# A change to a kernel

A Trainium2 kernel in raw Bass. Each change is traced through the code before it is run; then its result is given, and at the end why.

## The inputs

From the reference program:

~~~python
kernel_name = 'mk_vit_tower_d2_tok_img768_r4_b35e6d'
~~~

The reference program's inputs, by name, type and shape:

~~~text
x: float32 [16, 96, 96, 3]
L0_tok_W_proj: float32 [768, 192]
L0_tok_b_proj: float32 [192]
L0_tok_cls_token: float32 [1, 1, 192]
L0_tok_pos_embedding: float32 [37, 192]
L0_attn_ln1_g: float32 [192]
L0_attn_ln1_b: float32 [192]
L0_attn_Wq: float32 [192, 192]
L0_attn_bq: float32 [192]
L0_attn_Wk: float32 [192, 16]
L0_attn_bk: float32 [16]
L0_attn_Wv: float32 [192, 16]
L0_attn_bv: float32 [16]
L0_attn_ln2_g: float32 [192]
L0_attn_ln2_b: float32 [192]
L0_attn_Wg: float32 [192, 8]
L0_attn_bg: float32 [8]
L0_attn_W1: float32 [8, 192, 768]
L0_attn_b1: float32 [8, 768]
L0_attn_W2: float32 [8, 768, 192]
L0_attn_b2: float32 [8, 192]
L0_ffn_w1: float32 [192, 96]
L0_ffn_b1: float32 [96]
L0_ffn_w2: float32 [96, 8]
L0_ffn_b2: float32 [8]
L0_ffn_down_w: float32 [8, 192, 256]
L0_ffn_down_b: float32 [8, 256]
L0_ffn_up_w: float32 [8, 256, 192]
L0_ffn_gamma: float32 [192]
L0_ffn_beta: float32 [192]
L1_attn_w_qkv: float32 [192, 576]
L1_attn_w_proj: float32 [192, 192]
L1_attn_b_proj: float32 [192]
L1_attn_temperature: float32 [12, 1, 1]
L1_ffn_slots: float32 [64, 192]
L1_ffn_scale: float32 [64]
L1_ffn_fc1_weight: float32 [64, 192, 768]
L1_ffn_fc1_bias: float32 [64, 768]
L1_ffn_fc2_weight: float32 [64, 768, 192]
L1_ffn_fc2_bias: float32 [64, 192]
L1_ffn_norm_weight: float32 [192]
~~~

## The kernel

This version passes the check below. Parts that the changes do not touch are left out, as marked.

~~~python
from contextlib import ExitStack
import numpy as np
import concourse.bass as bass
from concourse import mybir
F32 = mybir.dt.float32
I32 = mybir.dt.int32
ALU = mybir.AluOpType
ACT = mybir.ActivationFunctionType
X = mybir.AxisListType.X
B, IMG, PATCH, CH = 16, 96, 16, 3
D = 192
KH = D // 2
KQ = D // 3
S = (IMG // PATCH) ** 2 + 1
NTOK = B * S
IPT = 3
TR = IPT * S
TT = -(-B // IPT)
NPAD = TR * TT
LAST = NTOK - (TT - 1) * TR
NH = NTOK // 2
HEADS, HD = 12, 16
HH = HEADS // 2
HW = HH * S
NE = 8
FF = 768
FT = FF // 128
DZ = 256
ZT = DZ // 128
SLOTS = 64
GS = 8
NG = SLOTS // GS
QP = GS // 2
# ... lines 34 to 39 left out
RT = 64
UNITS = (NTOK - 1) // RT
UR = 2 * RT
HOME = UNITS * RT
EARLY = 2
KA, KB = 128, D - 128
LEVELS = -(-(NTOK - RT) // RT)
# ... lines 47 to 59 left out
        lo, hi = CONSTS[name]
# ... lines 61 to 91 left out
def bcast(ap, axis, n):
    ap = ap.unsqueeze(axis)
    shape = list(ap.shape)
    shape[axis] = n
    return ap.broadcast_to(shape)
def vit_tower(nc, w, consts, out):
    with ExitStack() as ctx:
# ... lines 99 to 101 left out
        def sem(name):
            if name not in sems:
                sems[name] = ctx.enter_context(nc.semaphore(name))
            return sems[name]
        ps = ctx.enter_context(nc.psum_tensor("ps", [128, 8, 512], F32))
        fc1 = sb("fc1", [128, 2, QP * 3 * FF])
        fc2 = sb("fc2", [128, 2, GS * FT * D])
        fc1v = fc1[:, :, :].rearrange("p u (q c f) -> p u q c f", q=QP, c=3)
        fc2v = fc2[:, :, :].rearrange("p u (s m d) -> p u s m d", s=GS, m=FT)
        wa, wb = fc1[:, 1, :], fc2[:, 1, :]
        at = [0, 0]
        def carve(which, parts, n):
            lo = at[which]
            at[which] = lo + n
            assert at[which] <= QP * 3 * FF
            return (wa, wb)[which][0:parts, lo:lo + n]
        w1_cols = fc1[:, :, :].rearrange("p u n -> p (u n)")[:, 0:NE * 2 * FF]
        w1r = w1_cols.rearrange("p (e k f) -> p e k f", e=NE, k=2)
        w2_cols = fc2[:, 0, :]
        w2r = w2_cols.rearrange("p (e m d) -> p e m d", e=NE, m=FT)
        at[0] = NE * 2 * FF - QP * 3 * FF
        wproj = carve(0, 128, KT * D).rearrange("p (k d) -> p k d", k=KT)
        downr = carve(0, 128, 2 * 3 * DZ).rearrange("p (u c f) -> p u c f", u=2, c=3)
        upr = carve(0, 128, 2 * ZT * D).rearrange("p (u j d) -> p u j d", u=2, j=ZT)
        xin = carve(1, B * WP, PATCH * IMG * CH).rearrange("p (r v c) -> p r v c", r=PATCH, v=WP)
        patT = carve(1, 128, KT * B * 36).rearrange("p (k n) -> p k n", k=KT)
        at[1] = 0
        rep = carve(1, TR, IPT * TR).rearrange("p (r n) -> p r n", r=IPT)
        kblk = carve(1, KH, 2 * 2 * 2 * HW).rearrange("p (u c i n) -> p u c i n", u=2, c=2, i=2)
        vblk = carve(1, TR, 2 * 2 * 4 * 51).rearrange("p (u n c) -> p u n c", u=2, c=51)
        qT = carve(1, KH, 2 * NPAD).rearrange("p (c n) -> p c n", c=2)
        kT = carve(1, KH, 2 * NPAD).rearrange("p (c n) -> p c n", c=2)
        ob = carve(1, 128, 2 * D).rearrange("p (u d) -> p u d", u=2)
        at[1] = 0
        hT = carve(1, 128, (ZT + 1) * NPAD).rearrange("p (m n) -> p m n", m=ZT + 1)
        ohT = carve(1, 128, NPAD)
        xs = carve(1, UR, UNITS * D).rearrange("p (u d) -> p u d", u=UNITS)
        xk = carve(1, 128, 2 * 2 * UR).rearrange("p (v k n) -> p v k n", v=2, k=2)
        hs = carve(1, UR, FF)
        hk = carve(1, 128, FT * UR).rearrange("p (m n) -> p m n", m=FT)
        ys = carve(1, UR, UNITS * D).rearrange("p (u d) -> p u d", u=UNITS)
        zeros = carve(1, UR, D)
        krot, ktmp, kq = (carve(0, TR, TT * HD).rearrange("p (t d) -> p t d", t=TT) for _ in range(3))
        order = carve(1, TR, NCONST - NKEEP)
        before, ones = order[:, 0:TR], order[:, TR:2 * TR]
        level, tile_number = order[:, 2 * TR:2 * TR + LEVELS], order[0:1, 2 * TR + LEVELS:2 * TR + LEVELS + UNITS]
# ... lines 148 to 154 stand in the diff
        prow = carve(0, TR, TT * NE).rearrange("p (t e) -> p t e", t=TT)
        row_sum = carve(0, TR, TT)
        row_home = carve(0, TR, TT)
        row_place = carve(0, TR, TT)
        hot = carve(0, TR, EARLY * TT * UR).rearrange("p (v t n) -> p v t n", v=EARLY, t=TT)
        places = order[:, 2 * TR + LEVELS + UNITS:2 * TR + LEVELS + UNITS + EARLY * UR].rearrange("p (v n) -> p v n", v=EARLY)
        zT = (hT[:, 0:ZT, :], xs.rearrange("p u d -> p (u d)")[:, 0:ZT * NPAD].rearrange("p (m n) -> p m n", m=ZT))
        rT = hT[0:KH, ZT, :]
        cst = sb("cst", [128, NKEEP])
        def const(name, parts=128):
            lo, hi = CONSTS[name]
            return cst[0:parts, lo:hi]
        ident = const("ident")
# ... lines 168 to 187 left out
        m6 = sb("m6", [TR, 4, TT])
        sst = sb("sst", [SLOTS, 12])
        place = sb("place", [TR, TT], I32)
        tile_expert = sb("tile_expert", [1, UNITS], I32)
        xsorted = nc.dram_tensor("xsorted", (UNITS * UR, D), F32).ap()
        ysorted = nc.dram_tensor("ysorted", (HOME + NE * RT, D), F32).ap()
# ... lines 194 to 234 left out
        oh = share(TR, TT, NE)
# ... lines 236 to 241 left out
        comb = share(TR, TT, SLOTS)
        yg = share(128, 2, 3, QP, 32)
        hid = share(128, FF)
        hidT = share(128, FT, 2, 128)
        yslot = share(128, D)
        xe = share(TR, TT, GS, B)
        cmT = share(128, NPAD)
        mxd = share(SLOTS, 2, B)
        mxc = share(TR, 2, TT)
        disp = cmT[0:SLOTS, :]
        def load(eng, dst, src, name):
            eng.dma_start(dst, src).then_inc(sem(name), 16)
        def rowb(v, n):
            return v.unsqueeze(0).broadcast_to([n, v.shape[0]])
        w2d = w["L0_attn_W2"].rearrange("e (p m) d -> p e m d", m=FT)
        downd = w["L0_ffn_down_w"].rearrange("e (c p) f -> e p c f", c=3)
        upd = w["L0_ffn_up_w"].rearrange("e (p j) d -> e p j d", j=ZT)
        downbd = w["L0_ffn_down_b"].rearrange("e (p j) -> e p j", j=ZT)
        fc1d = w["L1_ffn_fc1_weight"].rearrange("(g q two) (p c) f -> g q (two p) (c f)", q=QP, two=2, c=3)
        fc1t = w["L1_ffn_fc1_weight"].rearrange("(g q two) (p c) f -> g c (two p) q f", q=QP, two=2, c=3)
        fc2d = w["L1_ffn_fc2_weight"].rearrange("(g s) (p m) d -> g s p (m d)", s=GS, m=FT)
# ... lines 263 to 265 left out
        def expert_loads(sp, lo, hi):
            wide = w["L0_attn_W1"][lo:hi].rearrange("e k f -> k e f")
            load(sp, w1r[:, lo:hi, 0], wide[0:KA], "ld_moe")
            load(sp, w1r[0:KB, lo:hi, 1], wide[KA:D], "ld_moe")
        def down_load(sp, u, e):
            for n in range(2):
                load(sp, downr[KQ * n:KQ * n + KQ, u], downd[e], f"ld_down_{u}")
            load(sp, downb[:, u], downbd[e], f"ld_down_{u}")
        def up_load(sp, u, e):
            load(sp, upr[:, u], upd[e], f"ld_up_{u}")
        def fc1_load(sp, u, q, g):
            load(sp, fc1[:, u, q * 3 * FF:(q + 1) * 3 * FF], fc1d[g, q], f"ld_fc1_{u}")
        def fc1_third(sp, u, c, g, q0=0, q1=QP):
            load(sp, fc1v[:, u, q0:q1, c, :], fc1t[g, c][:, q0:q1, :], f"ld_fc1_{u}")
        def fc2_load(sp, u, g, lo=0, hi=GS):
            for i in range(lo, hi):
                par, slot = i // QP, i % QP * 2 + i // QP
                load(sp, fc2[:, u, slot * FT * D:(slot + 1) * FT * D], fc2d[g, slot], f"ld_fc2_{u}_{par}")
# ... lines 284 to 289 stand in the diff
            load(sp, fb1[0:GS, u], fb1d[g], f"ld_fb1_{u}")
        def bias2_load(sp, u, g):
            load(sp, fb2[0:GS, u], fb2d[g], f"ld_fb2_{u}")
        patches = fc1[0:B * WP, 0, 0:WP * PDIM].rearrange("p (v f) -> p v f", v=WP)
# ... lines 294 to 302 left out
        def emb_in(m, n):
            return ps[0:KH, 4 + 2 * m + n, 0:288].rearrange("p (x b y) -> p b y x", x=3, b=B)
        def hid_out(k, par):
            return hidT[:, 3 * k:3 * k + 3, par, :].rearrange("p m (q two b) -> p m q two b", q=QP, two=2)[:, :, :, par, :]
        def hid_in(k, par):
            return ps[:, 3 + k, 0:384].rearrange("p (m q two b) -> p m q two b", m=3, q=QP, two=2)[:, :, :, par, :]
        NORM = {n: i for i, n in enumerate(("ln1", "ln2", "ffn", "ln3", "tok"))}
        ROOT = {n: i for i, n in enumerate(("ln1", "in0", "ln2", "slots", "ffn", "u", "ln3", "tok0", "tok"))}
        VARIANCE = {n: i for i, n in enumerate(("in0", "ln2", "slots", "ffn", "u", "ln3", "tok0"))}
        VARIANCE["ln1"] = VARIANCE["in0"]
        TURN = {n: i for i, n in enumerate(("ln1", "ln2", "ffn", "ln3", "tok"))}
        PAIRS = B // 2
# ... lines 315 to 319 left out
        def _(sp):
            load(sp, cst[:, :], consts[:, 0:NKEEP], "ld_cst")
            xd = w["x"].rearrange("b (v r) x c -> (b v) r (x c)", v=WP)
            for k in range(4):
                load(sp, xin[:, 4 * k:4 * k + 4].rearrange("p r v c -> p r (v c)"), xd[:, 4 * k:4 * k + 4], f"ld_x{k}")
                if k == 0:
                    load(sp, wproj[:], w["L0_tok_W_proj"].rearrange("(k p) d -> p k d", p=128), "ld_wproj")
            for i, n in enumerate(("ln1_g", "ln1_b", "ln2_g", "ln2_b")):
                for k in range(2):
                    load(sp, lnv[:, i, k:k + 1], w[f"L0_attn_{n}"][KH * k:KH * k + KH].unsqueeze(1), "ld_ln")
# ... lines 330 to 370 left out
            for lo, hi, name in ((EARLY, EARLY + 1, "ld_xs_first"), (EARLY + 1, UNITS, "ld_xs_rest")):
                for u in range(2):
                    load(sp, xs[RT * u:RT * u + RT, lo:hi],
                         xsorted[HOME * u:HOME * u + HOME].rearrange("(k p) d -> p k d", p=RT)[:, lo:hi], name)
# ... lines 375 to 380 left out
            for p in range(UNITS):
                sp.wait_ge(sem("y_out"), p + 1)
                for u in range(2 if p < NE else 1):
                    load(sp, ysorted[HOME * u + RT * p:HOME * u + RT * p + RT], ys[RT * u:RT * u + RT, p], "st_sorted")
# ... lines 385 to 389 left out
            for q in range(QP):
# ... lines 391 to 393 left out
            for q in range(QP):
# ... lines 395 to 397 left out
            sp.wait_ge(sem("tp"), 3 * TURN["tok"] + 3)
            load(sp, ht_rows[:, :], fc1d[NG - 1, QP - 1], "ld_extra")
# ... lines 400 to 404 left out
            def refill(u, g, last=False):
                sp.wait_ge(sem("fc1_used"), g * 3 + 6)
                bias1_load(sp, u, g + 2)
                for q in range(QP - (last and u == 1)):
                    fc1_load(sp, u, q, g + 2)
# ... lines 410 to 415 stand in the diff
            sp.wait_ge(sem("fc1_used"), 4)
            bias1_load(sp, 0, 2)
            fc1_third(sp, 0, 0, 2)
# ... lines 419 to 421 left out
            for q0 in (0, QP // 2):
                fc1_third(sp, 0, 2, 2, q0, q0 + QP // 2)
# ... lines 424 to 426 left out
            refill(1, 1)
            with sp.Fori(1, NG // 2 - 2) as g2:
                for u in range(2):
# ... lines 430 to 435 stand in the diff
            for j in range(TT // 2):
                sp.wait_ge(sem("out_ready"), j + 1)
                n = 2 if j < TT // 2 - 1 else 1
                to = rows[2 * j * TR:(2 * j + n) * TR].rearrange("(t p) d -> p t d", p=TR)
                load(sp, to[0:even], h[0:even, 2 * j:2 * j + n, :], "stored")
                load(sp, to[even:TR], h[even:TR, 2 * j:2 * j + n, :], "stored")
            load(sp, rows[full:NTOK], h[0:LAST, TT - 1, :], "stored")
            sp.wait_ge(sem("stored"), 16 * (2 * (TT // 2) + 1))
        def embed(pe, mm, k):
            for v in range(2):
                pe.wait_ge(sem(f"patches_copied{v}"), k + 1)
            for m in range(2):
                for n in range(2):
                    ins = mm(ps[0:KH, 4 + 2 * m + n, 0:288], wproj[:, k, KH * m:KH * m + KH],
# ... lines 450 to 453 left out
        def _(pe):
            idn = ident
            def mm(o, l, r, start=True, stop=True, **k):
                return pe.matmul(o, l, r, start=start, stop=stop, **k)
            def keep_clock(bank, n):
                for _ in range(n):
                    mm(ps[:, bank, 0:384], ident, cst[:, 0:384])
            def to_features(name, src):
                for j in range(TT // 2):
                    for i in range(2):
                        tt = 2 * j + i
                        pe.wait_ge(sem("rows"), TT * NORM[name] + tt + 1)
# ... lines 466 to 553 left out
            for k in range(KT):
# ... lines 555 to 565 left out
                if k >= 1:
                    embed(pe, mm, k - 1)
            embed(pe, mm, KT - 1)
# ... lines 569 to 575 left out
            keep_clock(7, 5)
# ... lines 577 to 579 left out
            for tt in range(TT):
                pe.wait_ge(sem("cols"), 3 * TURN["ln1"] + tt // 2 + 1)
                for k in range(2):
                    ins = mm(ps[0:TR, 3 + tt // 2, W3 * (tt % 2):W3 * (tt % 2) + W3],
# ... lines 584 to 586 left out
            keep_clock(7, 18)
            to_features("ln2", t)
            pe.wait_ge(sem("ld_small"), 16 * N_SMALL)
            for tt in range(TT):
                pe.wait_ge(sem("cols"), 3 * TURN["ln2"] + tt // 2 + 1)
                for k in range(2):
                    ins = mm(ps[0:TR, 6, NE * tt:NE * tt + NE], xT[:, k, TR * tt:TR * tt + TR], wg0[:, k, :],
                             k == 0, k == 1)
# ... lines 595 to 602 stand in the diff
            def pick(p):
                pe.wait_ge(sem("hot"), p + 1)
                if p >= 1:
                    pe.wait_ge(sem("xk"), p)
                for k in range(2):
                    n = (KA, KB)[k]
                    for tt in range(TT):
                        ins = mm(ps[0:n, 7, UR * k:UR * k + UR], t[:, tt, KA * k:KA * k + n], hot[:, p, tt, :],
                                 tt == 0, tt == TT - 1)
                ins.then_inc(sem("x_tp"), 1)
            def x_transposes(p):
                if p == EARLY:
                    pe.wait_ge(sem("ld_xs_first"), 32)
                if p == EARLY + 1:
                    pe.wait_ge(sem("ld_xs_rest"), 32)
                if p >= 1:
                    pe.wait_ge(sem("xk"), p)
                for k in range(2):
                    ins = pe.transpose(ps[0:(KA, KB)[k], 7, UR * k:UR * k + UR], xs[:, p, KA * k:KA * k + (KA, KB)[k]], idn)
                ins.then_inc(sem("x_tp"), 1)
            def up(p):
# ... lines 624 to 626 left out
                for n in range(2):
                    for k in range(2):
                        rows = (KA, KB + 1)[k]
                        ins = mm(ps[0:RT, n, 0:384], xk[0:rows, p % 2, k, 0:RT],
                                 w1_cols[0:rows, bass.ds(extra[p] * (2 * FF) + (FF * k + 384 * n), 384)], k == 0, k == 1)
                        if p < NE:
                            ins = mm(ps[RT:UR, n, 0:384], xk[0:rows, p % 2, k, RT:UR],
                                     w1r[0:rows, p, k, 384 * n:384 * n + 384], k == 0, k == 1)
                    ins.then_inc(sem("up_mm"), 1)
            def h_transposes(p):
                pe.wait_ge(sem("gelu"), 2 * p + 2)
                for n in range(2):
                    for m in range(3):
                        ins = pe.transpose(ps[:, 4 + n, 128 * m:128 * m + 128], hs[:, 3 * n + m:FF:FT], idn)
                    ins.then_inc(sem("h_tp"), 1)
            def down(p):
# ... lines 643 to 646 left out
                for m in range(FT):
                    ins = mm(ps[0:RT, 6, 0:D], hk[:, m, 0:RT],
                             w2_cols[:, bass.ds(extra[p] * (FT * D) + D * m, D)], m == 0, m == FT - 1)
                    if p < NE:
                        ins = mm(ps[RT:UR, 6, 0:D], hk[:, m, RT:UR], w2r[:, p, m, :], m == 0, m == FT - 1)
                ins.then_inc(sem("moe_y_mm"), 1)
            keep_clock(4, 5)
# ... lines 654 to 661 left out
            for p in range(UNITS):
                h_transposes(p)
                if p == 0:
# ... lines 665 to 675 stand in the diff
            ins.then_inc(sem("ohT_tp"), 1)
            pe.wait_ge(sem("ohT"), 2)
            pe.wait_ge(sem("ld_b2"), 16)
            for tt in range(TT):
                ins = mm(ps[0:TR, tt // 2, D * (tt % 2):D * (tt % 2) + D], ohT[:, TR * tt:TR * tt + TR], b2pad[:])
            ins.then_inc(sem("b2_mm"), 1)
            pe.wait_ge(sem("slots_rows"), 1)
            for c in range(2):
# ... lines 684 to 690 stand in the diff
                for i in range(2):
                    tt = 2 * j + i
                    pe.wait_ge(sem("rows"), TT * NORM["ffn"] + tt + 1)
# ... lines 694 to 698 left out
            pe.wait_ge(sem("cols"), 3 * TURN["ffn"] + 3)
            for c in range(3):
                for n in range(2):
# ... lines 702 to 712 stand in the diff
                                     x64[KQ * n:KQ * n + KQ, c, :], c == 0, c == 2)
                            if c == 2:
                                ins.then_inc(sem("ffn_z_mm"), 1)
            def expert_pair(e2, last):
                for u in range(2):
                    e = e2 * 2 + u
                    if not (last and u):
                        hidden(1 - u, e2 + u, e * 4 + 4)
                    pe.wait_ge(sem("ffn_z"), e * 4 + 4)
                    pe.wait_ge(sem(f"ld_up_{u}"), e2 * 16 + 16)
                    for tt in range(TT):
                        if tt >= 2:
                            pe.wait_ge(sem("ffn_y"), e * TT + tt)
                        else:
                            pe.wait_ge(sem("ffn_y"), e * TT + 1)
                        for j in range(ZT):
# ... lines 729 to 739 stand in the diff
            keep_clock(7, 11)
            to_features("ln3", t)
            pe.wait_ge(sem("cols"), 3 * TURN["ln3"] + 2)
            keys_queries(0, (0, 1))
            for tt in range(TT):
                pe.wait_ge(sem("cols"), 3 * TURN["ln3"] + tt // 2 + 1)
                for k in range(2):
                    ins = mm(ps[0:TR, 4 + tt // 2, D * (tt % 2):D * (tt % 2) + D], xT[:, k, TR * tt:TR * tt + TR],
# ... lines 748 to 754 left out
            for j in range(3):
                ins = mm(ps[0:TR, 5 + j, 0:2 * D], idn[0:TR, 0:TR],
                         h[:, 2 * j:2 * j + 2, :].rearrange("p a b -> p (a b)"), True, False, skip_group_check=True)
                if j < 2:
                    ins.then_inc(sem(("cm_tp", "fc1_used")[j]), (1, 3)[j])
            keep_clock(3, 5)
            to_features("tok", t)
            pe.wait_ge(sem("slT"), 1)
            for n in range(2):
                pe.wait_ge(sem("cols"), 3 * TURN["tok"] + n + 2)
                for k in range(2):
                    ins = mm(ps[SLOTS * n:SLOTS * n + SLOTS, n, 0:NH], slT[:, k, 0:SLOTS], xT[:, k, NH * n:NH * n + NH], k == 0, k == 1)
                ins.then_inc(sem("disp_mm"), 1)
            pe.wait_ge(sem("logits"), 2)
# ... lines 769 to 772 left out
            sel = const("sel")
            def hidden_bias(u, loads):
                pe.wait_ge(sem(f"ld_fb1_{u}"), loads)
                for n in range(2):
                    mm(ps[:, n, 0:384], sel, fb1[:, u, 384 * n:384 * n + 384], True, False, skip_group_check=True)
# ... lines 778 to 784 left out
            for c in range(3):
                for tt in range(TT):
                    n = IPT if tt < TT - 1 else 1
                    if c == 0:
                        pe.wait_ge(sem("dm"), tt // 2 + 1)
                    for par in range(2):
# ... lines 791 to 806 stand in the diff
                                ins = mm(ps[32 * q:32 * q + 32, n, 0:384], yg[:, u, c, q, :],
                                         weights[:, c, 384 * n:384 * n + 384], False, c == 2,
# ... lines 809 to 814 stand in the diff
                    ins.then_inc(sem("cm_tp"), 1)
                    pe.wait_ge(sem("hid"), g * 2 + 2)
                    pe.wait_ge(sem("cmT"), g * 2 + 2)
                    for m in range(FT):
                        ins = pe.transpose(ps[:, 3 + m // 3, 128 * (m % 3):128 * (m % 3) + 128], hid[:, m:FF:FT], idn)
                        if m % 3 == 2:
                            ins.then_inc(sem("hidT_tp"), 1)
                    pe.wait_ge(sem(f"ld_fb2_{u}"), g2 * 16 + 16)
                    mm(ps[:, 2, 0:D], sel, fb2[:, u], True, False, skip_group_check=True)
                    pe.wait_ge(sem("hidT"), g * 4 + 4)
                    for par in range(2):
# ... lines 826 to 831 stand in the diff
                                ins = mm(ps[32 * q:32 * q + 32, 2, 0:D], hidT[:, m, par, 32 * q:32 * q + 32],
                                         weights[:, m, :], False, m == FT - 1 and par == 1, skip_group_check=True)
                    ins.then_inc(sem("fc2_used"), 1)
                    if not (last and u):
                        hidden_bias(1 - u, (g2 + u) * 16 + 16)
                    pe.wait_ge(sem("yslot"), g + 1)
                    for tt in range(TT):
                        ins = mm(ps[0:TR, 5 + tt // 2, D * (tt % 2):D * (tt % 2) + D], cmT[:, TR * tt:TR * tt + TR],
                                 yslot[:], False, False, skip_group_check=True)
                        if last and u and tt % 2:
                            ins.then_inc(sem("combined"), 1)
            with pe.Fori(0, NG // 2 - 1) as g2:
                group_pair(g2, False)
            group_pair(NG // 2 - 1, True)
# ... lines 846 to 853 left out
        def _(dve):
            step = Steps(dve, "dve_step")
            def stats(src, done=0):
                for half in HALVES:
                    ins = None
                    for tt in half:
# ... lines 860 to 863 left out
                    for tt in half:
                        ins = dve.bn_aggr(mv[:, tt, :], st[:, tt, :])
                    ins.then_inc(sem("var"), 1)
            def normalise(name, src, dst, done=0, r=None):
                r = rs if r is None else r
                stats(src, done)
                for i, half in enumerate(HALVES):
                    dve.wait_ge(sem("var"), 2 * VARIANCE[name] + i + 1)
                    dve.wait_ge(sem("rstd"), 2 * ROOT[name] + i + 1)
                    for tt in half:
                        dve.tensor_scalar(dst[:, tt, :], src[:, tt, :], mv[:, tt, 0:1], r[:, tt:tt + 1],
                                          ALU.subtract, ALU.mult).then_inc(sem("rows"), 1)
                dve.wait_ge(sem("rows"), TT * NORM[name] + TT)
            def attention():
                def before(j):
# ... lines 879 to 887 left out
                def after(j):
# ... lines 889 to 940 left out
            half = HD // 2
# ... lines 942 to 945 left out
            dve.tensor_tensor(ktmp[:, :, 0:half], k0[:, :, half:HD], table("sin", 0, half), ALU.mult)
            step(dve.tensor_tensor(ktmp[:, :, half:HD], k0[:, :, 0:half], table("sin", half, HD), ALU.mult))
# ... lines 948 to 950 left out
            dve.tensor_tensor(kq[:, :, 0:half], kq[:, :, 0:half], ktmp[:, :, half:HD], ALU.add)
            step(dve.tensor_tensor(kq[:, :, half:HD], kq[:, :, half:HD], ktmp[:, :, 0:half], ALU.add))
            q4 = heads(t[:], HEADS)
            step(dve.tensor_tensor(q4, heads(qkv[:, :, 0:D], HEADS), bcast(kq, 2, HEADS), ALU.mult))
            step(dve.tensor_reduce(s0[:, 0], q4, X, ALU.add))
# ... lines 956 to 958 left out
            step(dve.tensor_scalar(s0[:, 1], s0[:, 0], float(HEADS), None, ALU.mult))
            step(dve.reciprocal(s0[:, 1], s0[:, 1]))
            step(dve.scalar_tensor_tensor(out=s0[:, 0], in0=s0[:, 0], scalar=float(HEADS), in1=s0[:, 1],
# ... lines 962 to 976 left out
            first_max(lg, oh[:])
            dve.tensor_scalar(oh[:, TT - 1, :], oh[:, TT - 1, :], const("valid", TR), None, ALU.mult)\
                .then_inc(sem("onehot"), 1)
            dve.wait_ge(sem("onehot"), 1)
            dve.wait_ge(sem("ld_order"), 16)
            step(dve.tensor_tensor(prow, oh[:], bcast(home, 1, TT), ALU.mult))
            step(dve.tensor_reduce(row_home, prow, X, ALU.add))
# ... lines 984 to 1006 stand in the diff
            dve.tensor_scalar(tile_expert[:], owned, float(NE - 1), None, ALU.min)\
                .then_inc(sem("tile_expert"), 1)
            step(dve.tensor_reduce(row_sum, prow, X, ALU.add))
            dve.tensor_tensor(place[:], row_sum, row_home, ALU.add).then_inc(sem("place"), 1)
            step(dve.tensor_tensor(row_place, row_sum, row_home, ALU.add))
            for p in range(EARLY):
                dve.tensor_tensor(hot[:, p], bcast(places[:, p], 1, TT), bcast(row_place, 2, UR), ALU.is_equal)\
                    .then_inc(sem("hot"), 1)
            step(dve.tensor_tensor(dmask[:], bcast(const("eye"), 1, HEADS), bcast(temp[:], 2, S), ALU.mult))
            step(dve.tensor_scalar(dmask[:], dmask[:], -1.0, 1.0, ALU.mult, ALU.add))
            for p in range(UNITS):
# ... lines 1018 to 1021 left out
            def expert_pair(e2, last):
                for u in range(2):
                    e = e2 * 2 + u
# ... lines 1025 to 1028 left out
                    for tt in range(TT):
# ... lines 1030 to 1033 left out
                        if last and u and tt:
# ... lines 1035 to 1065 left out
            dve.tensor_tensor(lg[:], lg[:], bcast(m6[:, 0, :], 2, NE), ALU.subtract).then_inc(sem("router_sub"), 1)
# ... lines 1067 to 1082 left out
            dve.tensor_tensor(gate[:], oh[:], bcast(m6[:, 1, :], 2, NE), ALU.mult).then_inc(sem("ffn_y"), 1)
# ... lines 1084 to 1118 left out
            for i, half in enumerate(HALVES):
                dve.wait_ge(sem("rstd"), 2 * ROOT["tok"] + i + 1)
                lo, hi = half[0], half[-1] + 1
                step(dve.scalar_tensor_tensor(out=rs3[:, lo:hi], in0=rs2[:, lo:hi], scalar=1e5, in1=m6[:, 3, lo:hi],
                                              op0=ALU.mult, op1=ALU.min))
                for tt in half:
                    dve.tensor_scalar(t[:, tt, :], a[:, tt, :], rs3[:, tt:tt + 1], None, ALU.mult)\
                        .then_inc(sem("rows"), 1)
            dve.wait_ge(sem("rows"), TT * NORM["tok"] + TT)
# ... lines 1128 to 1131 left out
            dve.wait_ge(sem("soft_zero"), 1)
            def by_image(ap):
                return ap.rearrange("p (b s) -> p b s", s=S)
            for n in range(2):
                dve.wait_ge(sem("logits"), n + 1)
                ins = dve.tensor_reduce(mxd[:, 0, 8 * n:8 * n + 8], by_image(hid[0:SLOTS, NH * n:NH * n + NH]), X, ALU.max)
# ... lines 1138 to 1144 left out
            step(dve.tensor_reduce(mxc[:, 0, :], cps, X, ALU.max))
            dve.wait_ge(sem("disp_exp"), 1)
            dd = by_image(disp[:, 0:NTOK])
            step(dve.tensor_reduce(mxd[:, 0, :], dd, X, ALU.add))
            step(dve.reciprocal(mxd[:, 1, :], mxd[:, 0, :]))
            dve.tensor_tensor(dd, dd, bcast(mxd[:, 1, :], 2, S), ALU.mult).then_inc(sem("disp"), 1)
            dve.tensor_tensor(comb[:], cps, bcast(mxc[:, 0, :], 2, SLOTS), ALU.subtract).then_inc(sem("comb_sub"), 1)
            dve.wait_ge(sem("disp_tp"), 1)
            for j in range(TT // 2):
                tiles = slice(2 * j, 2 * j + 2)
                dve.tensor_tensor(dmt[:, tiles],
                                  bcast(ps[0:TR, 4, 0:TT * SLOTS].rearrange("p (t s) -> p t s", t=TT)[:, tiles], 2, IPT),
                                  bcast(bcast(const("vmask", TR), 1, 2), 3, SLOTS), ALU.mult).then_inc(sem("dm"), 1)
            dve.wait_ge(sem("comb_exp"), 1)
            step(dve.tensor_reduce(mxc[:, 0, :], comb[:], X, ALU.add))
            step(dve.reciprocal(mxc[:, 1, :], mxc[:, 0, :]))
            dve.tensor_tensor(comb[:], comb[:], bcast(mxc[:, 1, :], 2, SLOTS), ALU.mult).then_inc(sem("comb"), 1)
# ... lines 1162 to 1168 stand in the diff
                dve.wait_ge(sem("hidT_tp"), g * 2 + 1)
                for par in range(2):
                    dve.tensor_copy(hid_out(0, par), hid_in(0, par)).then_inc(sem("hidT"), 1)
# ... lines 1172 to 1179 left out
        def _(act):
# ... lines 1181 to 1198 left out
            def attention():
                def values(j):
# ... lines 1201 to 1203 left out
                    for x in range(IPT):
                        ins = act.activation(
                            vblk[:, j % 2, :, 17 * x:17 * x + HD],
                            ps[0:TR, 7, 0:2 * D].rearrange("p (g n) -> p g n", g=8)[:, :, HD * x:HD * x + HD],
                            ACT.Identity, scale=const("vmask", TR)[:, x:x + 1])
# ... lines 1209 to 1249 left out
            for tt in range(TT):
                ins = act.activation(a[:, tt, :], h[:, tt, :], ACT.Identity, scale=rs[:, tt:tt + 1],
                                     bias=m6[:, 1, tt:tt + 1])
            ins.then_inc(sem("s0_exp"), 1)
# ... lines 1254 to 1259 stand in the diff
                    act.wait_ge(sem("up_mm"), 2 * p - 2)
                for k in range(2):
                    n = (KA, KB)[k]
                    ins = act.activation(xk[0:n, p % 2, k, :], ps[0:n, 7, UR * k:UR * k + UR], ACT.Identity,
                                         scale=lnx[0:n, 0, k:k + 1], bias=lnx[0:n, 1, k:k + 1])
# ... lines 1265 to 1279 stand in the diff
            for j in range(TT // 2):
                act.wait_ge(sem("tp"), 3 * TURN["ffn"] + j + 1)
                for n in range(2):
# ... lines 1283 to 1285 left out
                    at_, to = lo - 2 * TR * j, lo - NH * n
                    act.activation(x64[KQ * n:KQ * n + KQ, 0:2, to:to + hi - lo],
                                   ps[0:KQ, j, 0:4 * TR].rearrange("p (c n) -> p c n", c=2)[:, :, at_:at_ + hi - lo],
                                   ACT.Copy)
                    ins = act.activation(x64[KQ * n:KQ * n + KQ, 2, to:to + hi - lo],
                                         ps[0:KQ, 3 + j, at_:at_ + hi - lo], ACT.Copy)
                ins.then_inc(sem("cols"), 1)
            act.wait_ge(sem("router_mm"), 1)
            for n in range(2):
                act.activation(rT[:, NH * n:NH * n + NH], ps[0:KH, 6 + n, 0:NH], ACT.Gelu, bias=b1s[:, 0:1])\
                    .then_inc(sem("router_h"), 1)
            def hidden(u, e2, e):
                act.wait_ge(sem(f"ld_down_{u}"), e2 * 48 + 48)
                for q in range(2 * ZT):
                    act.wait_ge(sem("ffn_z_mm"), e * 4 + (q + 1))
                    act.activation(zT[u][:, q // 2, NH * (q % 2):NH * (q % 2) + NH], ps[:, q, 0:NH], ACT.Gelu,
                                   bias=downb[:, u, q // 2:q // 2 + 1]).then_inc(sem("ffn_z"), 1)
            hidden(0, 0, 0)
            act.wait_ge(sem("router_sub"), 1)
            act.activation(lg[:], lg[:], ACT.Exp).then_inc(sem("router_exp"), 1)
            with act.Fori(0, NE // 2 - 1) as e2:
                hidden(1, e2, e2 * 2 + 1)
                hidden(0, e2 + 1, e2 * 2 + 2)
            hidden(1, NE // 2 - 1, NE - 1)
# ... lines 1310 to 1312 left out
            for tt in range(TT):
                act.wait_ge(sem("centred"), tt + 1)
                act.activation(t[:, tt, :], a[:, tt, :], ACT.Square, accum_out=m6[:, 2, tt:tt + 1])\
                    .then_inc(sem("squares"), 1)
            columns("tok")
            act.wait_ge(sem("soft_zero"), 1)
            for n in range(2):
                act.wait_ge(sem("disp_mm"), n + 1)
                act.activation(hid[0:SLOTS, NH * n:NH * n + NH], ps[SLOTS * n:SLOTS * n + SLOTS, n, 0:NH], ACT.Copy)\
                    .then_inc(sem("logits"), 1)
            act.wait_ge(sem("disp_sub"), 1)
            act.activation(disp[:, 0:NTOK], disp[:, 0:NTOK], ACT.Exp).then_inc(sem("disp_exp"), 1)
            act.wait_ge(sem("comb_sub"), 1)
            act.activation(comb[:], comb[:], ACT.Exp).then_inc(sem("comb_exp"), 1)
# ... lines 1327 to 1333 stand in the diff
                    act.activation(hid[:, 384 * n:384 * n + 384], ps[:, n, 0:384], ACT.Gelu).then_inc(sem("hid"), 1)
                act.wait_ge(sem("cm_tp"), g + 2)
                act.activation(cmT[:, 3 * TR:NPAD], ps[:, 4, 0:3 * TR], ACT.Copy).then_inc(sem("cmT"), 1)
                act.wait_ge(sem("hidT_tp"), g * 2 + 2)
                for par in range(2):
                    act.activation(hid_out(1, par), hid_in(1, par), ACT.Copy).then_inc(sem("hidT"), 1)
        @block.gpsimd
        def _(pool):
            step = Steps(pool, "pool_step")
            def root(out_, factors, name):
                for i, half in enumerate(HALVES):
                    lo, hi = half[0], half[-1] + 1
# ... lines 1346 to 1349 left out
                    pool.tensor_tensor(out_[:, lo:hi], ve[:, lo:hi], const("mhalf", TR)[:, lo:hi], ALU.pow)\
                        .then_inc(sem("rstd"), 1)
            def slots_root():
                pool.wait_ge(sem("var"), 2 * VARIANCE["slots"] + 2)
                step(pool.tensor_scalar(sst[:, 11:12], sst[:, 9:10], float(D), None, ALU.mult))
                step(pool.tensor_tensor(sst[:, 10:11], sst[:, 11:12], const("mhalf", SLOTS)[:, 0:1], ALU.pow))
                pool.tensor_scalar(sst[:, 10:11], sst[:, 10:11], 1e5, None, ALU.min).then_inc(sem("rstd"), 2)
            def keys():
                for j in range(B // 2):
                    pool.wait_ge(sem("qk1"), 2 if j < B // 4 else 6)
                    if j >= 2:
                        pool.wait_ge(sem("s_mm"), j - 1)
                    for i in range(2):
                        b = 2 * j + i
                        for c in range(2):
                            ins = pool.tensor_tensor(kblk[:, j % 2, c, i, :].rearrange("p (x n) -> p x n", x=HH),
                                                     bcast(kT[:, c, S * b:S * b + S], 1, HH),
                                                     bcast(const("kmask", KH), 2, S), ALU.mult)
# ... lines 1368 to 1372 left out
            pool.memset(fb2[:], 0.0).then_inc(sem("pads_zero"), 1)
            pool.wait_ge(sem("ld_cst"), 16)
            twice = (1.0 + LN_EPS, LN_EPS * LN_EPS, ALU.mult, ALU.add)
# ... lines 1376 to 1382 stand in the diff
            pool.memset(hT[:, :, NTOK:NPAD], 0.0).then_inc(sem("h_pads"), 1)
            root(rs, plus, "ln2")
            slots_root()
# ... lines 1386 to 1391 left out
            pool.wait_ge(sem("st_sorted"), 16 * (UNITS + NE))
# ... lines 1393 to 1400 left out
            pool.tensor_copy(vblk[:].rearrange("p u n (x c) -> p (u n) x c", x=IPT)[:, :, :, HD],
                             bcast(const("vmask", TR), 1, 16)).then_inc(sem("v_ones"), 1)
            pool.tensor_copy(rep.rearrange("p r (x n) -> p r x n", x=IPT),
                             bcast(const("ident", TR)[:, 0:TR].rearrange("p (r n) -> p r n", r=IPT), 2, IPT))\
                .then_inc(sem("rep"), 1)
            keys()
            root(rs2, twice, "tok0")
            for half in HALVES:
                lo, hi = half[0], half[-1] + 1
# ... lines 1410 to 1430 stand in the diff
                                                 bcast(comb[:, tt, bass.ds(g * GS, GS)], 2, B),
                                                 bcast(const("bmask", TR)[:, B * tt:B * tt + B], 1, GS), ALU.mult)
                    ins.then_inc(sem("xe"), 1)
# ... lines 1434 to 1440 left out
def kernel(**inputs):
# ... lines 1442 to 1452 left out
    out = nc.dram_tensor("out", (B, S, D), F32, kind="ExternalOutput").ap()
# ... lines 1454 to 1456 left out
~~~

## The check

Each version is built for the chip and then run in the instruction-level simulator with its race detector on. The run must end, and the outputs must be finite and agree with the reference within bounds. A version can fail by a data race, a semaphore race, a deadlock, NaN or inf, wrong values, a read of memory that it has not written, or a refusal by the build. The simulator fills memory that was never written with NaN and refuses most reads of bytes that still belong to an earlier tile.

## Change 1, to the kernel above

~~~diff
--- before.py
+++ after.py
@@ -148,7 +148,7 @@
         home, shift = order[:, NCONST - NKEEP - 2 * NE:NCONST - NKEEP - NE], order[:, NCONST - NKEEP - NE:]
         count = carve(0, TR, NE * LEVELS).rearrange("p (e l) -> p e l", e=NE)
         ntile = carve(0, TR, 4 * NE).rearrange("p (n e) -> p n e", n=4)
-        run = carve(0, TR, (TT + 1) * NE).rearrange("p (t e) -> p t e", t=TT + 1)
+        total = carve(0, TR, NE)
         below = carve(0, TR, NE * NE).rearrange("p (a b) -> p a b", a=NE)
         owner = carve(0, 1, UNITS * NE).rearrange("p (t e) -> p t e", t=UNITS)
         owned = carve(0, 1, UNITS)
@@ -284,6 +284,7 @@
         fc1x = ht_rows[:, :].rearrange("p (c f) -> p c f", c=3)
         fc2x = {slot: rows[:, 0:FT * D].rearrange("p (m d) -> p m d", m=FT)
                 for slot, rows in ((GS - 2, xT_rows), (GS - 1, a_rows), (GS - 3, dmt_rows))}
+        HF = FT * D // 2
         def fc2x_load(sp, slot):
             load(sp, fc2x[slot].rearrange("p m d -> p (m d)"), fc2d[NG - 2, slot], "ld_extra")
         def bias1_load(sp, u, g):
@@ -410,6 +411,8 @@
                 sp.wait_ge(sem("fc2_used"), g + 1)
                 bias2_load(sp, u, g + 2)
                 for par in range(2):
+                    if last and u and par:
+                        break
                     for q in range(QP):
                         if not (last and u == 0 and 2 * q + par in fc2x):
                             fc2_load(sp, u, g + 2, par * QP + q, par * QP + q + 1)
@@ -430,6 +433,11 @@
                     refill(u, g2 * 2 + u)
             for u in range(2):
                 refill(u, NG - 4 + u, True)
+            for lo in (0, HF):
+                for q in range(QP):
+                    at_ = (2 * q + 1) * FT * D + lo
+                    load(sp, fc2[:, 1, at_:at_ + HF], fc2d[NG - 1, 2 * q + 1][:, lo:lo + HF],
+                         "ld_fc2_end" if lo else "ld_fc2_1_1")
             full = (TT - 1) * TR
             rows = out.rearrange("b s d -> (b s) d")
             even = 96
@@ -595,8 +603,12 @@
             ins.then_inc(sem("gate_mm"), 1)
             pe.wait_ge(sem("ld_order"), 16)
             pe.wait_ge(sem("onehot"), 1)
-            mm(ps[0:TR, 5, 0:TT * NE], ones, oh[:].rearrange("p t e -> p (t e)")).then_inc(sem("total_mm"), 1)
-            ins = mm(ps[0:TR, 6, TT * NE:2 * TT * NE], before, oh[:].rearrange("p t e -> p (t e)"))
+            onehot = oh[:].rearrange("p t e -> p (t e)")
+            mm(ps[0:TR, 5, 0:TT * NE], ones, onehot).then_inc(sem("total_mm"), 1)
+            ins = mm(ps[0:TR, 6, TT * NE:2 * TT * NE], before, onehot, True, True, skip_group_check=True)
+            for back in range(1, TT):
+                ins = mm(ps[0:TR, 6, (TT + back) * NE:2 * TT * NE], ones, onehot[:, 0:(TT - back) * NE], False,
+                         True, skip_group_check=True)
             ins.then_inc(sem("count_mm"), 1)
             def expert_of(p):
                 return pe.value_load(tile_expert[0:1, p:p + 1], min_val=0, max_val=NE - 1)
@@ -665,11 +677,13 @@
                     extra += [expert_of(6), expert_of(7)]
                 if p == 1:
                     extra += [expert_of(8)]
-                if p + 2 < UNITS:
+                if 1 <= p < UNITS - 2:
                     x_transposes(p + 2)
                 if p + 1 < UNITS:
                     up(p + 1)
                 down(p)
+                if p == 0:
+                    x_transposes(EARLY)
             for tt in range(TT):
                 ins = pe.transpose(ps[0:NE, 7 if tt < 4 else 3, TR * (tt % 4):TR * (tt % 4) + TR], oh[:, tt, :],
                                    idn[0:TR, 0:TR])
@@ -684,7 +698,7 @@
                 ins = pe.transpose(ps[0:KH, 7, SLOTS * c:SLOTS * c + SLOTS], slots[:, KH * c:KH * c + KH],
                                    idn[0:SLOTS, 0:SLOTS])
             ins.then_inc(sem("slots_tp"), 1)
-            keep_clock(4, 17)
+            keep_clock(4, 21)
             pe.wait_ge(sem("b2_added"), 1)
             pe.wait_ge(sem("slT"), 1)
             for j in range(TT // 2):
@@ -702,11 +716,11 @@
                     ins = mm(ps[0:KH, 6 + n, 0:NH], w1s[KQ * n:KQ * n + KQ, c, :], x64[KQ * n:KQ * n + KQ, c, :],
                              c == 0, c == 2)
             ins.then_inc(sem("router_mm"), 1)
-            def hidden(u, e2, after):
+            def hidden(u, e2, after, parts=range(ZT)):
                 pe.wait_ge(sem(f"ld_down_{u}"), e2 * 48 + 48)
                 if after is not None:
                     pe.wait_ge(sem("ffn_z"), after)
-                for j in range(ZT):
+                for j in parts:
                     for c in range(3):
                         for n in range(2):
                             ins = mm(ps[:, 2 * j + n, 0:NH], downr[KQ * n:KQ * n + KQ, u, c, j:DZ:ZT],
@@ -729,11 +743,12 @@
                             ins = mm(ps[0:TR, 4 + tt % 2, 0:D], zT[u][:, j, TR * tt:TR * tt + TR], upr[:, u, j, :],
                                      j == 0, j == ZT - 1)
                         ins.then_inc(sem("ffn_y_mm"), 1)
-            hidden(0, 0, None)
+            hidden(0, 0, None, (0,))
             pe.wait_ge(sem("router_h"), 2)
             for tt in range(TT):
                 ins = mm(ps[0:TR, 6, NE * tt:NE * tt + NE], rT[:, TR * tt:TR * tt + TR], w2s[:])
             ins.then_inc(sem("logits_mm"), 1)
+            hidden(0, 0, None, (1,))
             with pe.Fori(0, NE // 2 - 1) as e2:
                 expert_pair(e2, False)
             expert_pair(NE // 2 - 1, True)
@@ -791,16 +806,15 @@
                         ins = mm(ps[64 * par:64 * par + 64, 2 + c, 96 * tt:96 * tt + 32 * n],
                                  a[:, tt, c:D:3], dmt[:, tt, 0:n, par:SLOTS:2])
                 ins.then_inc(sem("y_mm"), 1)
-            pe.wait_ge(sem("y_copied"), 6)
             def group_pair(g2, last):
                 for u in range(2):
                     g = g2 * 2 + u
-                    pe.wait_ge(sem("yg"), g + 1)
                     first_elsewhere, second_elsewhere = last and u == 1, last and u == 0
                     pe.wait_ge(sem(f"ld_fc1_{u}"), g2 * 16 * QP + 16 * (QP - first_elsewhere))
                     if second_elsewhere:
                         pe.wait_ge(sem("ld_extra"), 16 * (1 + len(fc2x)))
                     for c in range(3):
+                        pe.wait_ge(sem("yg"), g2 * 6 + (u * 3 + c + 1))
                         for n in range(2):
                             for q in range(QP):
                                 weights = fc1x if first_elsewhere and q == QP - 1 else fc1v[:, u, q]
@@ -809,6 +823,8 @@
                                          skip_group_check=True)
                         ins.then_inc(sem("fc1_used"), 1)
                     pe.wait_ge(sem("xe"), g + 1)
+                    for half in range(2):
+                        pe.wait_ge(sem(f"y_copied{half}"), 3)
                     for tt in range(TT):
                         ins = pe.transpose(ps[:, 3 + tt // 3, TR * (tt % 3):TR * (tt % 3) + TR],
                                            xe[:, tt].rearrange("p s b -> p (s b)"), idn[0:TR, 0:TR])
@@ -826,6 +842,8 @@
                         own = QP - sum(slot % 2 == par for slot in fc2x) if second_elsewhere else QP
                         pe.wait_ge(sem(f"ld_fc2_{u}_{par}"), g2 * 16 * QP + 16 * own)
                         for m in range(FT):
+                            if last and u and par and m == FT // 2:
+                                pe.wait_ge(sem("ld_fc2_end"), 16 * QP)
                             for q in range(QP):
                                 slot = 2 * q + par
                                 weights = fc2x[slot] if second_elsewhere and slot in fc2x else fc2v[:, u, slot]
@@ -984,23 +1002,20 @@
             step(dve.scalar_tensor_tensor(out=row_home[:, TT - 1:TT], in0=row_home[:, TT - 1:TT], scalar=-1.0,
                                           in1=const("valid", TR), op0=ALU.add, op1=ALU.add))
             dve.wait_ge(sem("total_mm"), 1)
-            step(dve.tensor_copy(run[:, 1:TT + 1], ps[0:TR, 5, 0:TT * NE].rearrange("p (t e) -> p t e", t=TT)))
-            for tt in range(2, TT + 1):
-                step(dve.tensor_tensor(run[:, tt], run[:, tt], run[:, tt - 1], ALU.add))
-            step(dve.tensor_tensor(count, bcast(run[:, TT], 2, LEVELS), bcast(level, 1, NE), ALU.is_gt))
+            step(dve.tensor_reduce(total, ps[0:TR, 5, 0:TT * NE].rearrange("p (t e) -> p e t", t=TT), X, ALU.add))
+            step(dve.tensor_tensor(count, bcast(total, 2, LEVELS), bcast(level, 1, NE), ALU.is_gt))
             step(dve.tensor_reduce(ntile[:, 0, :], count, X, ALU.add))
             step(dve.tensor_tensor(below, bcast(ntile[:, 0, :], 1, NE),
                                    const("lower", TR).rearrange("p (a b) -> p a b", a=NE), ALU.mult))
             step(dve.tensor_reduce(ntile[:, 1, :], below, X, ALU.add))
             dve.tensor_tensor(ntile[:, 2, :], ntile[:, 0, :], ntile[:, 1, :], ALU.add)
-            dve.scalar_tensor_tensor(out=ntile[:, 3, :], in0=ntile[:, 1, :], scalar=float(RT), in1=shift,
-                                     op0=ALU.mult, op1=ALU.add)
+            step(dve.scalar_tensor_tensor(out=ntile[:, 3, :], in0=ntile[:, 1, :], scalar=float(RT), in1=shift,
+                                          op0=ALU.mult, op1=ALU.add))
             dve.wait_ge(sem("count_mm"), 1)
-            step(dve.tensor_tensor(run[:, 0:TT], run[:, 0:TT],
-                                   ps[0:TR, 6, TT * NE:2 * TT * NE].rearrange("p (t e) -> p t e", t=TT), ALU.add))
-            step(dve.scalar_tensor_tensor(out=prow, in0=run[:, 0:TT], scalar=float(RT),
-                                          in1=bcast(ntile[:, 3, :], 1, TT), op0=ALU.is_ge, op1=ALU.mult))
-            step(dve.tensor_tensor(prow, prow, run[:, 0:TT], ALU.add))
+            rank = ps[0:TR, 6, TT * NE:2 * TT * NE].rearrange("p (t e) -> p t e", t=TT)
+            step(dve.scalar_tensor_tensor(out=prow, in0=rank, scalar=float(RT), in1=bcast(ntile[:, 3, :], 1, TT),
+                                          op0=ALU.is_ge, op1=ALU.mult))
+            step(dve.tensor_tensor(prow, prow, rank, ALU.add))
             dve.tensor_tensor(owner, bcast(tile_number, 2, NE), bcast(ntile[0:1, 2, :], 1, UNITS), ALU.is_ge)
             step(dve.tensor_tensor(prow, prow, oh[:], ALU.mult))
             step(dve.tensor_reduce(owned, owner, X, ALU.add))
@@ -1162,7 +1177,7 @@
             for c in range(3):
                 dve.wait_ge(sem("y_mm"), c + 1)
                 dve.tensor_copy(ycmp[0:64, c], ps[0:64, 2 + c, :].rearrange("p (b j) -> p j b", b=B))\
-                    .then_inc(sem("y_copied"), 1)
+                    .then_inc(sem("y_copied0"), 1)
             with dve.Fori(0, NG) as g:
                 dve.wait_ge(sem("cm_tp"), g + 2)
                 dve.tensor_copy(cmT[:, 0:3 * TR], ps[:, 3, 0:3 * TR]).then_inc(sem("cmT"), 1)
@@ -1254,6 +1269,7 @@
             act.wait_ge(sem("s0_sub"), 1)
             act.activation(s0[:, 0], s0[:, 0], ACT.Exp, scale=HD ** -0.5).then_inc(sem("s0_exp"), 1)
             columns("ln2", 2)
+            act.activation(m6[0:1, 3, 0:1], ident[0:1, 0:1], ACT.Gelu)
             def x_features(p):
                 act.wait_ge(sem("x_tp"), p + 1)
                 if p >= 2:
@@ -1265,15 +1281,25 @@
                 ins.then_inc(sem("xk"), 1)
             act.wait_ge(sem("xk_ones"), 1)
             act.wait_ge(sem("ld_lnx"), 64)
-            x_features(0)
-            x_features(1)
-            for p in range(UNITS):
+            def gelus(p):
                 for n in range(2):
                     act.wait_ge(sem("up_mm"), 2 * p + n + 1)
                     act.activation(hs[:, 384 * n:384 * n + 384], ps[:, n, 0:384], ACT.Gelu).then_inc(sem("gelu"), 1)
+            def hidden_columns(p):
                 act.wait_ge(sem("h_tp"), 2 * p + 1)
                 act.activation(hk[:, 0:3, :].rearrange("p m n -> p (m n)"), ps[:, 4, 0:384], ACT.Copy)\
                     .then_inc(sem("hk0"), 1)
+            x_features(0)
+            gelus(0)
+            x_features(1)
+            hidden_columns(0)
+            gelus(1)
+            x_features(2)
+            hidden_columns(1)
+            x_features(3)
+            for p in range(2, UNITS):
+                gelus(p)
+                hidden_columns(p)
                 if p + 2 < UNITS:
                     x_features(p + 2)
             act.wait_ge(sem("h_pads"), 1)
@@ -1327,7 +1353,7 @@
             for c in range(3):
                 act.wait_ge(sem("y_mm"), c + 1)
                 act.activation(ycmp[64:128, c], ps[64:128, 2 + c, :].rearrange("p (b j) -> p j b", b=B), ACT.Copy)\
-                    .then_inc(sem("y_copied"), 1)
+                    .then_inc(sem("y_copied1"), 1)
             with act.Fori(0, NG) as g:
                 act.wait_ge(sem("fc1_used"), g * 3 + 6)
                 for n in range(2):
@@ -1376,7 +1402,6 @@
             root(rs2, twice, "ln1")
             root(rs, plus, "in0")
             pool.wait_ge(sem("emb_cols"), 4)
-            pool.memset(run[:, 0], 0.0)
             pool.memset(zeros, 0.0).then_inc(sem("zeros"), 1)
             pool.memset(xk[:], 1.0).then_inc(sem("xk_ones"), 1)
             pool.memset(ohT[:], 0.0)
@@ -1410,21 +1435,23 @@
                 pool.wait_ge(sem("squares"), hi)
                 pool.tensor_tensor(m6[:, 3, lo:hi], m6[:, 2, lo:hi], const("mhalf", TR)[:, lo:hi], ALU.pow)\
                     .then_inc(sem("rstd"), 1)
+            pool.wait_ge(sem("rows"), TT * NORM["tok"] + TT)
             pool.memset(hid[0:SLOTS, NTOK:NPAD], 0.0)
-            pool.memset(cmT[:], 0.0)
-            pool.memset(hidT[:], 0.0).then_inc(sem("soft_zero"), 1)
-            pool.wait_ge(sem("comb"), 1)
-            pool.wait_ge(sem("y_copied"), 6)
+            pool.memset(cmT[:], 0.0).then_inc(sem("soft_zero"), 1)
+            pool.wait_ge(sem("logits"), 2)
+            pool.memset(hidT[:], 0.0)
             with pool.Fori(0, NG // 2) as g2:
                 for u in range(2):
                     g = g2 * 2 + u
                     pool.wait_ge(sem("fc1_used"), g2 * 6 + 3)
                     for c in range(3):
-                        ins = pool.tensor_tensor(
+                        for half in range(2):
+                            pool.wait_ge(sem(f"y_copied{half}"), c + 1)
+                        pool.tensor_tensor(
                             yg[:, u, c].rearrange("p q (two b) -> p q two b", two=2),
                             bcast(ycmp[:, c, bass.ds(g * QP, QP), :], 2, 2),
-                            bcast(bcast(const("pmask"), 1, QP), 3, B), ALU.mult)
-                    ins.then_inc(sem("yg"), 1)
+                            bcast(bcast(const("pmask"), 1, QP), 3, B), ALU.mult).then_inc(sem("yg"), 1)
+                    pool.wait_ge(sem("comb"), 1)
                     pool.wait_ge(sem("cm_tp"), g + 1)
                     for tt in range(TT):
                         ins = pool.tensor_tensor(xe[:, tt],
~~~

### Trace

1. Diff, in order.
 - `run` becomes `total` (TR by 8), so later `carve(0, ...)` views move down.
 - `HF` = 6*192/2 = 576. The last `refill` skips the odd slots of `fc2[:, 1]`. New half loads go on `ld_fc2_1_1` and `ld_fc2_end`.
 - Rank matmuls accumulate in bank 6, columns 48:96.
 - `x_transposes(EARLY)` moves behind `down(0)`. `keep_clock(4, 21)` replaces 17.
 - `hidden` gains `parts`, and the first call is split around the router logits (bank 6).
 - PE waits `yg` per c; `y_copied` splits into `y_copied0` and `y_copied1`, awaited before the bank 3/4 transposes. PE waits `ld_fc2_end` at m == 3.
 - DVE drops the prefix chain. ACT gets a one-element Gelu into `m6[0:1, 3, 0:1]` and a new MoE order.
 - Pool drops the `run` memset, waits `rows` and `logits`, moves the `hidT` memset, counts `yg` per c and waits `comb` later.

2. Does the carve shift cross a chunk whose load has its own wait? Sizes: TT = 6, TR = 111, LEVELS = 9, UNITS = 9. `at[0]` starts at 12288-9216 = 3072. `wproj` takes it to 4224, `downr` 5760, `upr` 6528, the three rotary views 6816, `count` 6888, `ntile` 6920. `fc1` chunk 3 begins at 6912. `total` ends at 6928 instead of 6976, so every shifted view was in chunk 3 and remains there. The carved views are smaller in total, so space is no issue.

3. Are the ranks right? `before` writes tiles 0..5 with start. For back = 1, `onehot[:, 0:40]` goes to columns 56:96, so tile t receives tile t-1's total. Back = 2 adds tile t-2 from column 64; back = 5 adds tile 0 to tile 5. That is the exclusive prefix the removed loop built. The Trainium skill's PSUM page says a start clears written bits for the whole bank in its quadrants and then sets its own columns; all later targets lie within 48:96, so each adds. The cleared gate columns 0:48 keep their data and no further matmul adds to them here. `skip_group_check=True` is on each of the six.

4. DVE operands. `tensor_reduce(total, ... "p e t")` reads bank 5 after `total_mm` and yields [111, 8]. `bcast(total, 2, LEVELS)` matches `bcast(level, 1, NE)`. The scalar_tensor_tensor takes `rank` from PSUM and `ntile[:, 3]` from SBUF; the add takes `prow` from SBUF and `rank` from PSUM, so each has one PSUM tensor. `ntile[:, 3]` has gained its `step`, which replaces the step of the removed add. `rank` is now read twice, and `down(0)` will write bank 6, columns 0:192. Both reads are stepped before `place` and `hot`. `pick(0)` waits `hot`, and `down` needs hidden values derived from it, so that overwrite is later.

5. Does the removed memset leave an unwritten read? It only served `run[:, 0]`, whose printed readers are all gone. `total` is written by the reduce before `count` reads it.

6. MoE ordering. ACT: `x_features(0)`, `gelus(0)`, `x_features(1)`, `hidden_columns(0)`, `gelus(1)`, `x_features(2)`, `hidden_columns(1)`, `x_features(3)`, then triples. PE's opening, lines 654 to 661, and the waits atop `up` and `down` are left out. `pick(1)` needs `xk` >= 1, which `x_features(0)` supplies before ACT blocks on `up_mm` 1.
 - p = 0: `h_transposes(0)` needs gelu 2; `up(1)` can have xk 2 after `x_features(1)`; `down(0)` follows `hidden_columns(0)`; `x_transposes(2)` needs xk >= 2 and the first xs load.
 - ACT meanwhile: `gelus(1)` needs up_mm 3 and 4, from `up(1)`. `x_features(2)` needs x_tp 3 and up_mm 2, so slot 0 of `xk` is free of `up(0)`.
 - p = 1: `h_transposes(1)` needs gelu 4; `x_transposes(3)` needs xk 3, given by `x_features(2)`, which waits on nothing later; then `up(2)`, `down(1)`. `x_features(3)` needs x_tp 4 and up_mm 4.
 - p = 2 onward matches the former pattern; the last transpose is p = 6 for unit 8, and 1 <= p < 7 includes it.
 No cycle appears.

7. Can `hidden_columns(1)` overwrite `hk` under `down(0)`? It waits h_tp >= 3, from a transpose issued after `down(0)`. The TensorE page says matmuls complete in program order, which closes it.

8. Could the new Gelu write into live data? `m6[0, 3, 0]` is later written by Pool's pow after `squares`, which ACT itself increments after this instruction. `ident` comes from `cst`, loaded long before. Use of `m6[:, 3]` by DVE near `first_max` would be in left-out lines; printed uses at this stage name index 1 only. It stays the least visible point.

9. Router split. The first call (j = 0) fills banks 0 and 1 and increments `ffn_z_mm` to 2; the second fills 2 and 3, reaching 4. ACT produces `router_h` before its `hidden(0, 0, 0)`, so PE's wait in the middle has its producer ready. The ACT index q//2 equals j, so order agrees. `keep_clock` only adds dummy writes to the same bank at the same place.

10. `yg` counts. Pool adds three per group, so group (g2, u) spans 6*g2+3u+1 to +3, exactly PE's `g2 * 6 + (u * 3 + c + 1)`: 1..3 first, 22..24 last. Reuse of `yg[:, u]` waits fc1_used >= 6*g2+3. Since fc1_used starts at 3, group g-2 being done means 6*g2+3u, at most 6*g2+3; covered.

11. Bank hazards without the early `y_copied` wait. Copies read banks 2, 3 and 4; the hidden matmuls write 0 and 1. The transposes into 3 and 4 wait both halves at 3, and bank 2 comes after them. Each new semaphore has one incrementing engine, reaching 3. Pool waits both at c+1 before reading `ycmp[:, c]`. No printed wait on the old name remains.

12. Pool movement. `rows` at tok+6 follows the `rstd` increments Pool has already issued, so no cycle. DVE and ACT need `soft_zero` for `hid` and `cmT`, which still precede it; `logits` 2 is made by ACT from that. `hidT` is first overwritten by DVE and ACT after `hidT_tp`, whose chain runs through PE's `yg` wait and hence behind the memset on Pool. `xe` waits `comb` before reading it. Aliases inside `share` are left out.

13. Final loads. The last `refill` (u = 1, g = 5) waits fc2_used 6, then loads even slots. Offsets (2q+1)*1152+lo match slots 1, 3, 5, 7 of group 7. Four first halves bring `ld_fc2_1_1` from 192 to 256, the wait at g2 = 3. Four second halves give `ld_fc2_end` 64 = 16*QP, awaited before m = 3, where the column is 3*192 = 576 = HF. Each byte is loaded once.

14. Weighing: no printed line fails. The riskiest new access is the accumulating rank in bank 6, closed by `ins.then_inc(sem("count_mm"), 1)` on the last matmul and DVE's wait. The dummy Gelu into `m6` and unseen aliases leave some doubt, with a data race the likeliest alternative. The forecast is a pass.

Verdict before the run: it passes the check (chance of passing: 82 in 100).

### Result

The version passed the check. It also gave the right result on a Trainium2 chip.

## Why change 1 passed

A near version failed with a semaphore race:

~~~text
SemaphoreRace: DVE (I-3355) increments semaphore 211:y_copied from 2 to 3 and is not ordered after Pool (I-4289)'s wait for it >= 2, which can be met by Activation (I-3770) (incremented it to 2) and also by this update: on hardware the wait may pass after either.
~~~

From that version to this one:

~~~diff
--- before.py
+++ after.py
@@ -437,5 +437,6 @@
                 for q in range(QP):
                     at_ = (2 * q + 1) * FT * D + lo
-                    load(sp, fc2[:, 1, at_:at_ + HF], fc2d[NG - 1, 2 * q + 1][:, lo:lo + HF], "ld_fc2_1_1")
+                    load(sp, fc2[:, 1, at_:at_ + HF], fc2d[NG - 1, 2 * q + 1][:, lo:lo + HF],
+                         "ld_fc2_end" if lo else "ld_fc2_1_1")
             full = (TT - 1) * TR
             rows = out.rearrange("b s d -> (b s) d")
@@ -823,5 +824,6 @@
                         ins.then_inc(sem("fc1_used"), 1)
                     pe.wait_ge(sem("xe"), g + 1)
-                    pe.wait_ge(sem("y_copied"), 6)
+                    for half in range(2):
+                        pe.wait_ge(sem(f"y_copied{half}"), 3)
                     for tt in range(TT):
                         ins = pe.transpose(ps[:, 3 + tt // 3, TR * (tt % 3):TR * (tt % 3) + TR],
@@ -842,5 +844,5 @@
                         for m in range(FT):
                             if last and u and par and m == FT // 2:
-                                pe.wait_ge(sem("ld_fc2_1_1"), g2 * 16 * QP + 32 * QP)
+                                pe.wait_ge(sem("ld_fc2_end"), 16 * QP)
                             for q in range(QP):
                                 slot = 2 * q + par
@@ -1176,5 +1178,5 @@
                 dve.wait_ge(sem("y_mm"), c + 1)
                 dve.tensor_copy(ycmp[0:64, c], ps[0:64, 2 + c, :].rearrange("p (b j) -> p j b", b=B))\
-                    .then_inc(sem("y_copied"), 1)
+                    .then_inc(sem("y_copied0"), 1)
             with dve.Fori(0, NG) as g:
                 dve.wait_ge(sem("cm_tp"), g + 2)
@@ -1352,5 +1354,5 @@
                 act.wait_ge(sem("y_mm"), c + 1)
                 act.activation(ycmp[64:128, c], ps[64:128, 2 + c, :].rearrange("p (b j) -> p j b", b=B), ACT.Copy)\
-                    .then_inc(sem("y_copied"), 1)
+                    .then_inc(sem("y_copied1"), 1)
             with act.Fori(0, NG) as g:
                 act.wait_ge(sem("fc1_used"), g * 3 + 6)
@@ -1444,5 +1446,6 @@
                     pool.wait_ge(sem("fc1_used"), g2 * 6 + 3)
                     for c in range(3):
-                        pool.wait_ge(sem("y_copied"), 2 * c + 2)
+                        for half in range(2):
+                            pool.wait_ge(sem(f"y_copied{half}"), c + 1)
                         pool.tensor_tensor(
                             yg[:, u, c].rearrange("p q (two b) -> p q two b", two=2),
~~~

The riskiest spot is Pool's early start on `yg`. The old wait, `pool.wait_ge(sem("y_copied"), 6)`, asked for all increments (three from DVE, three from Activation), so no subset could meet it.

The change builds `yg` per third, so Pool must know that both halves of `ycmp[:, c]` are written. The near version waited `2 * c + 2` on the shared `y_copied`. At c = 0 that is 2, which DVE's copies for c = 0 and c = 1 can supply with no Activation copy done, leaving `ycmp[64:128, 0]` unready. The message shows this ambiguity: Pool's wait for >= 2, met by Activation's update to 2, and a DVE update from 2 to 3 not ordered after it.

Here DVE increments `y_copied0` and Activation `y_copied1`, and Pool runs `pool.wait_ge(sem(f"y_copied{half}"), c + 1)` for both. Each count has one in-order producer, so c + 1 names exactly that copy.

The rule comes from the message: no increment that is ordered neither after a partial wait nor after the increments it counts may be able to meet that wait. The DMA page warns of the same hazard for transfers in flight sharing a semaphore, and advises one semaphore per in-flight slot. Likely `ld_fc2_end` serves the rule too: with both halves on `ld_fc2_1_1`, the wait for 256 (192 + 64) could be filled partly by second-half completions. The message does not name that pair, and that fault alone was not run.

The trace in hindsight. The forecast was right. Step 11 decided it: "Each new semaphore has one incrementing engine, reaching 3", with Pool waiting both at c+1. On recount, `yg` ends at 22..24, `ld_fc2_1_1` goes from 192 to 256, and `ld_fc2_end` reaches 64.

Step 13 counted the split loads without saying why a second semaphore is needed, and step 14 named the bank 6 rank as the riskiest access instead of the partial waits. Step 6 left PE's opening and the waits atop `up` and `down` unseen, step 8 other uses of `m6[:, 3]`, and step 12 the aliases in `share`. The pass settles those doubts for the checker, and the chip run gave the right result.

To carry over. When a wait for the full total of a semaphore fed by two engines, or by several DMAs in flight, is turned into partial waits, check which mixes of increments can reach each partial count; give each producer or batch its own semaphore, unless the increments a wait does not count are ordered after the wait or after the increments it counts.
